# Output node phase (`nodes_out`): seven buffers, a new order of work on the Pool, Vector and Scalar engines, and revised module assertions

A Trainium2 kernel in raw Bass, reviewed for correctness before it was run.

## The reference

~~~python
import numpy as np
import jax
import jax.numpy as jnp
def _softmax(x, axis=-1):
    return jax.nn.softmax(x, axis=axis)
def _gelu(x):
    return jax.nn.gelu(x, approximate=True)
def _silu(x):
    return jax.nn.silu(x)
def _sigmoid(x):
    return jax.nn.sigmoid(x)
def _layernorm(x, axis=-1, eps=1e-05):
    m = jnp.mean(x, axis=axis, keepdims=True)
    v = jnp.var(x, axis=axis, keepdims=True)
    return (x - m) / jnp.sqrt(v + eps)
def _scatter_add(tgt, idx, src, axis=0):
    return tgt.at[idx].add(src)
def _segment_sum(src, seg, n):
    return jax.ops.segment_sum(src, seg, n)
kernel_name = 'mk_gnn_preln_d2_gnn_r32_f23904'
def setup_inputs(seed: int=0):
    np.random.seed(seed)
    _w = jnp.asarray
    def _rec_inputs():
        import jax
        import jax.numpy as jnp
        _gk = jax.random.key(seed)
        x = -0.000202 + 1 * jax.random.normal(jax.random.fold_in(_gk, 1), (50000, 128), jnp.float32)
        src = jax.random.randint(jax.random.fold_in(_gk, 2), (50000,), 0, 50000, jnp.int32)
        dst = jax.random.randint(jax.random.fold_in(_gk, 3), (50000,), 0, 50000, jnp.int32)
        _o = jnp.argsort(dst, stable=True)
        src = src[_o]
        dst = dst[_o]
        return (x, src, dst)
    x, src, dst = _rec_inputs()
    def _L0_gnn_setup():
        import jax, jax.numpy as jnp
        import numpy as np
        N = 50000
        E = 18750
        IN = 128
        H = 4
        C = 32
        B = 3
        NEG_SLOPE = 0.2
        key = jax.random.key(seed)
        ks = jax.random.split(key, 6)
        x = jax.random.normal(ks[0], (N, IN), dtype=jnp.float32)
        edge_index = jax.random.randint(ks[1], (2, E), 0, N)
        coeffs_t = jnp.array([0.25, 0.5, 0.25], dtype=jnp.float32)
        glorot_w = float(np.sqrt(2.0) * np.sqrt(6.0 / (H * C + IN)))
        glorot_a = float(np.sqrt(2.0) * np.sqrt(6.0 / (1 + C)))
        lin_weight = jax.random.uniform(ks[2], (B, H * C, IN), jnp.float32, -glorot_w, glorot_w)
        lin_bias = jnp.zeros((B, H * C), dtype=jnp.float32)
        att_src = jax.random.uniform(ks[3], (B, 1, H, C), jnp.float32, -glorot_a, glorot_a)
        att_dst = jax.random.uniform(ks[4], (B, 1, H, C), jnp.float32, -glorot_a, glorot_a)
        return {'x': x, 'edge_index': edge_index, 'coeffs_t': coeffs_t, 'lin_weight': lin_weight, 'lin_bias': lin_bias, 'att_src': att_src, 'att_dst': att_dst}
    _L0_gnn_all = _L0_gnn_setup()
    _L0_gnn_in = {k: v for k, v in _L0_gnn_all.items() if k in ('coeffs_t', 'lin_weight', 'lin_bias', 'att_src', 'att_dst')}
    del _L0_gnn_all
    def _L1_gnn_setup():
        import jax, jax.numpy as jnp
        import numpy as np
        N_NODES = 50000
        N_EDGES = 25000
        D_IN = 128
        D_OUT = 128
        key = jax.random.key(seed)
        ks = jax.random.split(key, 6)
        x = jax.random.normal(ks[0], (N_NODES, D_IN), dtype=jnp.float32)
        edge_index = jax.random.randint(ks[1], (2, N_EDGES), 0, N_NODES, dtype=jnp.int32)
        s1 = 1.0 / np.sqrt(2 * D_IN)
        s2 = 1.0 / np.sqrt(D_IN)
        W1 = jax.random.normal(ks[2], (2 * D_IN, D_IN), dtype=jnp.float32) * s1
        b1 = jnp.zeros((D_IN,), dtype=jnp.float32)
        W2 = jax.random.normal(ks[3], (D_IN, 1), dtype=jnp.float32) * s2
        b2 = jnp.zeros((1,), dtype=jnp.float32)
        Wl = jax.random.normal(ks[4], (D_IN, D_OUT), dtype=jnp.float32) * s2
        bl = jnp.zeros((D_OUT,), dtype=jnp.float32)
        return {'x': x, 'edge_index': edge_index, 'W1': W1, 'b1': b1, 'W2': W2, 'b2': b2, 'Wl': Wl, 'bl': bl}
    _L1_gnn_all = _L1_gnn_setup()
    _L1_gnn_in = {k: v for k, v in _L1_gnn_all.items() if k in ('W1', 'b1', 'W2', 'b2', 'Wl', 'bl')}
    del _L1_gnn_all
    return {'x': x, 'src': src, 'dst': dst, 'L0_gnn_coeffs_t': _L0_gnn_in['coeffs_t'], 'L0_gnn_lin_weight': _L0_gnn_in['lin_weight'], 'L0_gnn_lin_bias': _L0_gnn_in['lin_bias'], 'L0_gnn_att_src': _L0_gnn_in['att_src'], 'L0_gnn_att_dst': _L0_gnn_in['att_dst'], 'L1_gnn_W1': _L1_gnn_in['W1'], 'L1_gnn_b1': _L1_gnn_in['b1'], 'L1_gnn_W2': _L1_gnn_in['W2'], 'L1_gnn_b2': _L1_gnn_in['b2'], 'L1_gnn_Wl': _L1_gnn_in['Wl'], 'L1_gnn_bl': _L1_gnn_in['bl']}
def reference(x, src, dst, L0_gnn_coeffs_t, L0_gnn_lin_weight, L0_gnn_lin_bias, L0_gnn_att_src, L0_gnn_att_dst, L1_gnn_W1, L1_gnn_b1, L1_gnn_W2, L1_gnn_b2, L1_gnn_Wl, L1_gnn_bl):
    import jax
    import jax.numpy as jnp
    def _L0_gnn_ref(x, edge_index, coeffs_t, lin_weight, lin_bias, att_src, att_dst):
        import jax, jax.numpy as jnp
        import numpy as np
        N = 50000
        E = 18750
        IN = 128
        H = 4
        C = 32
        B = 3
        NEG_SLOPE = 0.2
        W = jnp.einsum('b,boi->oi', coeffs_t, lin_weight)
        bias = jnp.einsum('b,bo->o', coeffs_t, lin_bias)
        a_src = jnp.einsum('b,bqhc->qhc', coeffs_t, att_src)
        a_dst = jnp.einsum('b,bqhc->qhc', coeffs_t, att_dst)
        n = x.shape[0]
        xt = (x @ W.T + bias).reshape(n, H, C)
        alpha_src = jnp.sum(xt * a_src, axis=-1)
        alpha_dst = jnp.sum(xt * a_dst, axis=-1)
        row, col = (edge_index[0], edge_index[1])
        alpha = alpha_src[row] + alpha_dst[col]
        alpha = jax.nn.leaky_relu(alpha, NEG_SLOPE)
        amax = jax.ops.segment_max(alpha, col, num_segments=n)
        ex = jnp.exp(alpha - amax[col])
        denom = jax.ops.segment_sum(ex, col, num_segments=n)
        alpha = ex / (denom[col] + 1e-16)
        msg = xt[row] * alpha[..., None]
        out = jax.ops.segment_sum(msg, col, num_segments=n)
        return out.reshape(n, H * C)
    def _L1_gnn_ref(x, edge_index, W1, b1, W2, b2, Wl, bl):
        import jax, jax.numpy as jnp
        import numpy as np
        N_NODES = 50000
        N_EDGES = 25000
        D_IN = 128
        D_OUT = 128
        row, col = (edge_index[0], edge_index[1])
        n, d = x.shape
        xc = x[row]
        xn = x[col]
        h = jax.nn.relu(xc @ W1[:d] + xn @ W1[d:] + b1)
        mask = jax.nn.sigmoid(h @ W2 + b2)[:, 0]
        seg_sum = jax.ops.segment_sum(mask, row, num_segments=n)
        w = mask / (seg_sum[row] + 1e-09)
        agg = jax.ops.segment_sum(w[:, None] * xn, row, num_segments=n)
        deg = jax.ops.segment_sum(jnp.ones_like(mask), row, num_segments=n)
        out_emb = jnp.where((deg > 0)[:, None], 0.5 * x + 0.5 * agg, x)
        return jax.nn.relu(out_emb @ Wl + bl)
    edge_index = jnp.stack([src, dst])
    h = jnp.maximum(_layernorm(x, axis=-1), 0.0)
    x = x + _L0_gnn_ref(h, edge_index, L0_gnn_coeffs_t, L0_gnn_lin_weight, L0_gnn_lin_bias, L0_gnn_att_src, L0_gnn_att_dst)
    h = jnp.maximum(_layernorm(x, axis=-1), 0.0)
    x = x + _L1_gnn_ref(h, edge_index, L1_gnn_W1, L1_gnn_b1, L1_gnn_W2, L1_gnn_b2, L1_gnn_Wl, L1_gnn_bl)
    return x
_drawn_inputs = setup_inputs
def setup_inputs(seed=0):
    import zlib
    import numpy as np
    out = dict(_drawn_inputs(seed))
    spreads = {'L0_gnn_lin_bias': (0.0, 0.1), 'L1_gnn_b1': (0.0, 2.0), 'L1_gnn_bl': (0.0, 0.1)}
    factors = {'L0_gnn_att_dst': 11.114, 'L1_gnn_W1': 8.0, 'L1_gnn_W2': 8.0}
    for name, (base, spread) in spreads.items():
        noise = np.random.default_rng([zlib.crc32(name.encode()), seed]).standard_normal(out[name].shape)
        drawn = base * np.exp(spread * noise) if base else spread * noise
        out[name] = jnp.asarray(drawn.astype(out[name].dtype))
    for name, factor in factors.items():
        out[name] = (out[name] * factor).astype(out[name].dtype)
    return out
~~~

## The kernel before

This version passed the check below.

Parts that the change does not touch are left out, as marked.

~~~python
import concourse.bass as bass
from concourse import mybir
from contextlib import ExitStack
F32 = mybir.dt.float32
I32 = mybir.dt.int32
ALU = mybir.AluOpType
ACT = mybir.ActivationFunctionType
AX = mybir.AxisListType
P = 128
N = 50000
E = 50000
D = 128
HEADS = 4
CH = D // HEADS
SLICES = 3
EPS = 1e-5
SLOPE = 0.2
BIG = 1e38
EC = 14
T = 2 * EC * -(-E // (P * 2 * EC))
ECHUNKS = T // EC
SLOTS = EC + 1
PAD_DST = P * T - 1
SKIP = 1 << 17
LAST_FULL = (P - 1) * T
REST = E - LAST_FULL
NC = 10
NB = 5
NB_OUT = 6
NCHUNKS = N // (P * NC)
TAIL = N - NCHUNKS * P * NC
NGROUP = 3
NGROUPS = -(-NC // NGROUP)
assert ECHUNKS % 2 == 0 and NGROUPS % 2 == 0
assert 0 < T - NCHUNKS * NC <= NGROUP and (NCHUNKS - 2 + NB) * NC + NC <= T + 2 * EC + NC
XT = D + HEADS
XD = D + HEADS
PAIR = 2 * D
AGG = D + 2
RADIX = max(P, T)
def wait_past(eng, sem, value):
    if isinstance(value, int) and value <= 0:
        return
    eng.wait_ge(sem, value)
def wait_apart(eng, past, sem, value):
    wait_past(eng, sem, value)
    if not isinstance(value, int):
        eng.sem_inc(past, 1)
class Chunk:
    def __init__(self, c, buf, turn, parts=P, tiles=NC):
        self.c, self.buf, self.turn, self.parts, self.tiles = c, buf, turn, parts, tiles
    def rows(self, table, cols):
        if self.parts == P:
            part = table[bass.ds(self.c * (P * NC), P * NC), cols]
        else:
            part = table[NCHUNKS * P * NC:N, cols]
        return part.rearrange("(p j) f -> p j f", p=self.parts)
    def group(self, g):
        return self.c * NGROUPS + g, g % 2, g * NGROUP, min(NGROUP, self.tiles - g * NGROUP)
    def groups(self):
        return -(-self.tiles // NGROUP)
def groups_of(*chunks):
    return range(max(ch.groups() if ch else 0 for ch in chunks))
def uses(buf, buffers):
    return len(range(buf, NCHUNKS + 1, buffers))
def node_chunks(eng, body, lead, buffers):
    def at(c):
        if 0 <= c < NCHUNKS:
            return Chunk(c, c % buffers, c // buffers)
        return Chunk(c, c % buffers, c // buffers, parts=TAIL, tiles=1) if c == NCHUNKS else None
    turns = (NCHUNKS - lead) // buffers
    for c in range(-lead, buffers):
        body(*(at(c + i) for i in range(lead + 1)))
    with eng.Fori(1, turns) as k:
        for h in range(buffers):
            body(*(Chunk(buffers * k + (h + i), (h + i) % buffers, k + (h + i) // buffers) for i in range(lead + 1)))
    for c in range(buffers * turns, NCHUNKS + 1):
        body(*(at(c + i) for i in range(lead + 1)))
def edge_chunks(eng, body):
    body(0, 0, 0)
    body(1, 1, 0)
    with eng.Fori(1, ECHUNKS // 2) as k:
        body(2 * k, 0, k)
        body(2 * k + 1, 1, k)
class Mem:
    def __init__(self, nc, ctx):
        self.nc, self.ctx = nc, ctx
    def sb(self, name, shape, dt=F32):
        return self.ctx.enter_context(self.nc.sbuf_tensor(name, shape, dt))
    def ps(self, name, banks=1):
        return self.ctx.enter_context(self.nc.psum_tensor(name, [P, 512 * banks], F32))
    def sem(self, name):
        return self.ctx.enter_context(self.nc.semaphore(name))
    def sems(self, name, n):
        return [self.sem(f"{name}{i}") for i in range(n)]
class Const:
    def __init__(self, m):
        self.ident = m.sb("ident", [P, P])
        self.ones = m.sb("ones", [P, P])
        self.before = m.sb("before", [P, P])
        self.upto = m.sb("upto", [P, P])
        self.proj = m.sb("proj", [P, D + 2 * HEADS])
        self.proj_bias = m.sb("proj_bias", [P, D + 2 * HEADS])
        self.w1_src = m.sb("w1_src", [P, D])
        self.w1_dst = m.sb("w1_dst", [P, D])
        self.b1 = m.sb("b1", [P, D])
        self.w2 = m.sb("w2", [P, D])
        self.b2 = m.sb("b2", [P, 1])
# ... lines 109 to 127 left out
def constants(nc, m, k, coeffs, lin_weight, lin_bias, att_src, att_dst, w1, b1, w2, b2, wl, bl):
# ... lines 129 to 140 left out
    with nc.Block() as block:
# ... lines 142 to 163 left out
        def _(pool):
            wait_apart(pool, k.pool_past, filled, 1)
            nc.gpsimd.affine_select(out=k.ident[:, :], in_=k.ones[:, :], pattern=[[-1, P]], compare_op=ALU.is_equal,
                                    fill=0.0, base=0, channel_multiplier=1).then_inc(drawn, 1)
            nc.gpsimd.affine_select(out=k.before[:, :], in_=k.ones[:, :], pattern=[[1, P]], compare_op=ALU.is_gt,
                                    fill=0.0, base=0, channel_multiplier=-1).then_inc(drawn, 1)
            nc.gpsimd.affine_select(out=k.upto[:, :], in_=k.ones[:, :], pattern=[[-1, P]], compare_op=ALU.is_ge,
                                    fill=0.0, base=0, channel_multiplier=1).then_inc(drawn, 1)
            nc.gpsimd.iota(k.trash[:, :], pattern=[[0, 1]], base=N, channel_multiplier=1,
                           allow_small_or_imprecise_dtypes=True).then_inc(drawn, 1)
            wait_apart(pool, k.pool_past, drawn, 4)
        @block.vector
        def _(v):
# ... lines 177 to 206 left out
def edges_in(nc, m, k, e, src, dst, flag):
# ... lines 208 to 213 left out
    with nc.Block() as block:
# ... lines 215 to 230 left out
        def _(v):
            v.memset(e.src[:, :], 0)
            v.memset(e.dst[:, :], PAD_DST)
            v.memset(prev[:, :], 0).then_inc(blank, 1)
            v.wait_ge(loaded, 16 * 7)
            v.tensor_copy(e.dst_f[:, :], e.dst[:, :])
            v.tensor_copy(prev_f[:, :], prev[:, :]).then_inc(step, 1)
            v.wait_ge(step, 1)
            v.tensor_tensor(falls[:, :], prev_f[:, :], e.dst_f[:, :], op=ALU.is_gt).then_inc(step, 1)
            v.wait_ge(step, 2)
            v.tensor_reduce(fall[:, :], falls[:, :], AX.X, ALU.max).then_inc(step, 1)
            v.wait_ge(counted, 1)
            v.tensor_copy(flag[:, :], ps_f[0:1, 0:1]).then_inc(step, 1)
# ... lines 244 to 248 left out
def edges_sorted(nc, m, k, e, flag, by_low, by_dst):
# ... lines 250 to 267 left out
    with nc.Block() as block:
        @block.gpsimd
        def _(pool):
            nc.gpsimd.iota(number_i[:, :], pattern=[[1, RADIX]], base=0, channel_multiplier=0).then_inc(numbered, 1)
            with pool.If(pool.value_load(flag[0:1, 0:1], min_val=0, max_val=P) != 0):
                for n, radix, table in passes:
                    with pool.Fori(0, T) as t:
                        wait_apart(pool, k.pool_past, ready, n * T + t + 1)
                        pool.indirect_dma_start(table[:, :], bass.IndirectOffsetOnAxis(at_i[:, 0:1], 0), pair[:, :],
                                                None).then_inc(sent, 16)
                        wait_apart(pool, k.pool_past, sent, 16 * (n * T + t + 1))
                        pool.sem_inc(taken, 1)
        @block.sync
# ... lines 281 to 287 left out
        def _(pe):
            with pe.If(pe.value_load(flag[0:1, 0:1], min_val=0, max_val=P) != 0):
                for n, radix, table in passes:
                    pe.wait_ge(counted, n + 1)
                    pe.matmul(ps_c[:, 0:radix], k.ones[:, :], count[:, 0:radix], start=True, stop=True)
                    pe.matmul(ps_e[:, 0:radix], k.before[:, :], count[:, 0:radix], start=True,
                              stop=True).then_inc(summed, 1)
        @block.vector
        def _(v):
            with v.If(v.value_load(flag[0:1, 0:1], min_val=0, max_val=P) != 0):
# ... lines 298 to 306 left out
                for n, radix, table in passes:
# ... lines 308 to 315 left out
                    with v.Fori(0, T) as t:
                        v.scalar_tensor_tensor(out=count[:, 0:radix], in0=number[:, 0:radix],
                                               scalar=bucket[:, bass.ds(t, 1)], in1=count[:, 0:radix],
                                               op0=ALU.is_equal, op1=ALU.add).then_inc(step, 1)
                        v.wait_ge(step, t + (base + 1))
                    done[0] += T
                    v.sem_inc(counted, 1)
                    v.wait_ge(summed, n + 1)
                    link(v.tensor_copy(scrap[:, 0:radix], ps_c[:, 0:radix]))
                    link(v.tensor_tensor_scan(ends[:, 0:radix], k_ones(k, radix), scrap[:, 0:radix], 0.0,
# ... lines 326 to 329 left out
                    with v.Fori(0, T) as t:
# ... lines 331 to 333 left out
                        v.scalar_tensor_tensor(out=place[:, 0:radix], in0=number[:, 0:radix],
                                               scalar=bucket[:, bass.ds(t, 1)], in1=place[:, 0:radix],
                                               op0=ALU.is_equal, op1=ALU.add).then_inc(step, 1)
                        v.wait_ge(step, 2 * t + (base + 2))
                        v.tensor_copy(at_i[:, :], at[:, :])
                        v.tensor_copy(pair[:, :], pairs[:, bass.ds(t, 1), :].rearrange("p one two -> p (one two)")).then_inc(ready, 1)
# ... lines 340 to 347 left out
def edge_marks(nc, m, k, e, joint):
# ... lines 349 to 354 left out
    with nc.Block() as block:
        @block.vector
        def _(v):
# ... lines 358 to 388 left out
            link(v.tensor_scalar(e.pick_rev[:, 0:T][:, ::-1], src_f[:, :], 2.0, 1.0, op0=ALU.mult, op1=ALU.add))
def norm_stats(v, x, stats, parts, tiles):
    for j in tiles:
        ins = v.bn_stats(stats[0:parts, j, :], x(j))
    return ins
def norm_moments(v, stats, small, step, at, parts, tiles):
    st = stats[0:parts, 0:tiles, :]
    v.wait_ge(step, at + 1)
    v.tensor_tensor(small[0:parts, 0, 0:tiles], st[:, :, 1], st[:, :, 4], op=ALU.add)
    v.tensor_tensor(small[0:parts, 1, 0:tiles], st[:, :, 1], st[:, :, 4], op=ALU.subtract)
    v.tensor_tensor(small[0:parts, 2, 0:tiles], st[:, :, 2], st[:, :, 5], op=ALU.add).then_inc(step, 1)
    v.wait_ge(step, at + 2)
    v.tensor_tensor(small[0:parts, 3, 0:tiles], small[0:parts, 1, 0:tiles], small[0:parts, 1, 0:tiles], op=ALU.mult)
    v.tensor_scalar(small[0:parts, 2, 0:tiles], small[0:parts, 2, 0:tiles], 1.0 / D, None, op0=ALU.mult).then_inc(step, 1)
    v.wait_ge(step, at + 3)
NORM_STEPS = 3
def nodes_in(nc, m, k, e, x, by_src, by_dst, pairs):
# ... lines 406 to 437 left out
    with nc.Block() as block:
        @block.sync
        def _(sp):
            def body(now, _1, _2, _3, coming):
                if coming:
                    wait_apart(sp, k.sp_past, stored[coming.buf], 48 * coming.turn)
                    sp.dma_start(pair_rows[coming.buf][0:coming.parts, 0:coming.tiles, 0:D],
                                 coming.rows(x, slice(0, D))).then_inc(x_in[coming.buf], 16)
                if now:
                    part = (slice(0, now.parts), slice(0, now.tiles))
                    wait_apart(sp, k.sp_past, mul_kept, now.c * NGROUPS + now.groups())
                    for table, rows, width in ((by_src, src_rows, XT), (pairs, pair_rows, PAIR)):
                        sp.dma_start(now.rows(table, slice(0, width)), rows[now.buf][part]).then_inc(stored[now.buf], 16)
                    wait_apart(sp, k.sp_past, e_kept, now.c + 1)
                    sp.dma_start(by_dst[:, bass.ds(now.c * NC, columns(now)), :],
                                 dst_rows[now.buf][:, 0:columns(now), :]).then_inc(stored[now.buf], 16)
            node_chunks(sp, body, lead=4, buffers=NB)
            for h in range(NB):
                wait_apart(sp, k.sp_past, stored[h], 48 * uses(h, NB))
        @block.gpsimd
        def _(pool):
            def body(_0, _1, _2, _3, coming):
                if coming:
                    wait_apart(pool, k.pool_past, indexed, coming.c + 1)
                    wait_apart(pool, k.pool_past, stored[coming.buf], 48 * coming.turn)
                    for j in range(columns(coming)):
                        pool.indirect_dma_start(dst_rows[coming.buf][:, j, 0:D], None, x[:, :],
                                                bass.IndirectOffsetOnAxis(dst_at[coming.buf][:, j:j + 1], 0)
                                                ).then_inc(e_in[coming.buf], 16)
            node_chunks(pool, body, lead=4, buffers=NB)
        @block.vector
        def _(v):
            def indices(c, buf):
                v.tensor_copy(dst_at[buf][:, :], e.dst_pick[:, bass.ds(c * NC, NC)]).then_inc(indexed, 1)
            def statistics(ch):
# ... lines 473 to 476 left out
                for j in range(cols):
                    ins = v.bn_stats(stats[b][:, NC + j, :], dst_rows[b][:, j, 0:D])
                ins.then_inc(moments, 1)
                if not (isinstance(ch.c, int) and ch.c + NB > NCHUNKS):
                    indices(ch.c + NB, b)
                wait_past(v, norm_done, (ch.c - (NB - 1)) * NGROUPS)
                v.wait_ge(moments, 3 * ch.c + 1)
                for p, t in sections(ch):
                    st = stats[b][0:p, t, :]
                    v.tensor_tensor(s[0:p, 0, t], st[:, :, 1], st[:, :, 4], op=ALU.add)
                    v.tensor_tensor(s[0:p, 1, t], st[:, :, 1], st[:, :, 4], op=ALU.subtract)
                    ins = v.tensor_tensor(s[0:p, 2, t], st[:, :, 2], st[:, :, 5], op=ALU.add)
                ins.then_inc(moments, 1)
                v.wait_ge(moments, 3 * ch.c + 2)
                for p, t in sections(ch):
                    v.tensor_tensor(s[0:p, 3, t], s[0:p, 1, t], s[0:p, 1, t], op=ALU.mult)
# ... lines 493 to 627 left out
def attention(nc, m, k, e, by_src, by_dst, pairs, h_rev, sums, joint):
    HALF = EC // 2
# ... lines 630 to 669 left out
    PICKS = 16 * EC
    PUTS = 16 * EC
    STEPS = 13
    with nc.Block() as block:
# ... lines 674 to 850 left out
        def _(pe):
            def chunk(c, b, turn):
                for half in range(2):
                    pe.wait_ge(norm_done, 2 * c + half + 1)
                    wait_past(pe, turn_kept, 2 * c + half - 1)
                    for i in range(HALF):
# ... lines 857 to 865 left out
def joints(nc, m, k, e, x, pairs, h_rev, joint):
    W = D + HEADS
# ... lines 868 to 900 left out
    with nc.Block() as block:
        @block.vector
        def _(v):
# ... lines 904 to 953 left out
            link(v.tensor_scalar(h_put[:, :], edge0[:, :], float(SKIP), None, op0=ALU.add))
            v.wait_ge(summed, 1)
            v.wait_ge(gathered, 32)
            for i in range(2):
# ... lines 958 to 963 left out
                link(v.tensor_tensor(rows[i][:, 0:D], rows[i][:, 0:D], xrow[i][:, 0:D], op=ALU.add))
            norm_stats(v, lambda j: rows[j][:, 0:D], stats, P, range(2)).then_inc(normed_, 1)
            norm_moments(v, stats, small, normed_, 0, P, 2)
            link(v.scalar_tensor_tensor(out=small[:, 4, :], in0=small[:, 3, :], scalar=0.25, in1=small[:, 2, :],
# ... lines 968 to 983 left out
        def _(act):
            act.wait_ge(stage, 1)
            act.activation(fac[:, :, :], fac[:, :, :], ACT.Exp).then_inc(weighed, 1)
            act.wait_ge(stage, 3)
            act.activation(small[:, 5, :], small[:, 4, :], ACT.Sqrt, bias=k.eps[:, :]).then_inc(acts, 1)
            act.wait_ge(stage, 4)
            for i in range(2):
                act.activation(h[i][:, :], rows[i][:, 0:D], ACT.Relu, bias=small[:, 7, i:i + 1],
                               scale=small[:, 6, i:i + 1]).then_inc(h_kept, 1)
        @block.tensor
        def _(pe):
# ... lines 995 to 1005 left out
            for i in range(2):
                for j in range(2):
                    ins = pe.matmul(ps_s[:, i * W:(i + 1) * W], same[j][:, i, :], scaled[:, j, :], start=(j == 0), stop=(j == 1))
            ins.then_inc(summed, 1)
            for i in range(2):
                pe.wait_ge(h_kept, 2)
# ... lines 1012 to 1016 left out
        def _(pool):
            wait_apart(pool, k.pool_past, indexed, 1)
            for i in range(2):
                pool.indirect_dma_start(xrow[i][:, :], None, x[:, :],
                                        bass.IndirectOffsetOnAxis(key_at[i][:, 0:1], 0)).then_inc(gathered, 16)
            wait_apart(pool, k.pool_past, ready, 1)
            for i in range(2):
                pool.indirect_dma_start(pairs[:, :], bass.IndirectOffsetOnAxis(put[i][:, 0:1], 0), rows[i][:, :], None,
                                        bounds_check=N - 1, oob_is_err=False).then_inc(out, 16)
            pool.indirect_dma_start(h_rev.rearrange("p t f -> (p t) f"), bass.IndirectOffsetOnAxis(h_put[:, 0:1], 0),
                                    h[1][:, :], None, bounds_check=P * T - 1, oob_is_err=False).then_inc(out, 16)
            wait_apart(pool, k.pool_past, out, 48)
        @block.sync
        def _(sp):
# ... lines 1031 to 1033 left out
def messages(nc, m, k, e, halves, h_rev, sums):
    TG = 4
    tgroups = [(j, min(TG, EC - j)) for j in range(0, EC, TG)]
    NT = len(tgroups)
    VG = 3
    vgroups = [(j, min(VG, EC - j)) for j in range(0, EC, VG)]
    NV = len(vgroups)
# ... lines 1041 to 1072 left out
    STEPS = 3 + NT
    PER = EC // 2
# ... lines 1075 to 1083 left out
    with nc.Block() as block:
        @block.gpsimd
        def _(pool):
# ... lines 1087 to 1089 left out
            def add(c, b, j):
                wait_apart(pool, k.pool_past, added[j % 2], 16 * (PER * c + j // 2))
                pool.indirect_dma_start(sums[j % 2][:, :], bass.IndirectOffsetOnAxis(at_out[b][:, j:j + 1], 0),
                                        out[b][:, j, :], None, compute_op=ALU.add).then_inc(added[j % 2], 16)
            def chunk(c, b, ahead=True):
                if ahead:
                    wait_apart(pool, k.pool_past, ready, c + 3)
                    pick(b, 0)
                wait_apart(pool, k.pool_past, v_kept, NV * c + NV)
                wait_apart(pool, k.pool_past, to_done, c + 1)
                for j in range(EC):
                    add(c, b, j)
                    if ahead and j + 1 < EC:
                        pick(b, j + 1)
            for b in range(2):
                wait_apart(pool, k.pool_past, ready, b + 1)
                for j in range(EC):
                    pick(b, j)
# ... lines 1108 to 1114 left out
            for b in range(2):
                wait_apart(pool, k.pool_past, added[b], 16 * PER * ECHUNKS)
        @block.sync
        def _(sp):
            def chunk(c, b, turn):
                wait_apart(sp, k.sp_past, ends_in, c - 1)
                sp.dma_start(h_in[b][:, :, :], h_rev[:, bass.ds(c * EC, EC), :]).then_inc(landed[b], 16)
            edge_chunks(sp, chunk)
        @block.vector
        def _(v):
# ... lines 1125 to 1145 left out
            def chunk(c, b, turn, after=True):
                base = c * STEPS
                def at(n):
                    v.wait_ge(step, base + n)
                wait_past(v, scanned, c)
                v.wait_ge(ends_in, c + 1)
# ... lines 1152 to 1158 left out
                v.tensor_scalar(once[:, :], cnt[b][:, :], 1.0, None, op0=ALU.is_equal)
                v.tensor_scalar(less[:, :], keys[b][:, :], k.trash[:, :], None, op0=ALU.subtract).then_inc(step, 1)
                at(2)
                v.tensor_tensor(to_f[:, :], once[:, :], less[:, :], op=ALU.mult).then_inc(step, 1)
# ... lines 1163 to 1191 left out
        def _(act):
            def spread(c, b, turn):
                act.wait_ge(landed[b], 16 * (turn + 1))
                wait_past(act, scanned, c)
                act.activation(ends[:, :, 1:SLOTS].rearrange("p f j -> p j f"), h_in[b][:, :, :], ACT.Copy).then_inc(ends_in, 1)
# ... lines 1197 to 1199 left out
            def chunk(c, b, turn, after=True):
# ... lines 1201 to 1208 left out
                wait_past(act, msg_done, c)
                act.activation(mask[:, :], logit[:, :], ACT.Sigmoid, bias=k.b2[:, :]).then_inc(masked, 1)
                if not (isinstance(c, int) and c < 2):
                    for table in range(2):
# ... lines 1213 to 1233 left out
                    wait_past(pe, turn_kept, NT * c + g - 1)
                    for i in range(n):
                        ins = pe.transpose(ps_t[g % 2][:, i * P:(i + 1) * P], xn[b][:, :, 1 + j + i], k.ident[:, :])
                    ins.then_inc(turn_done, 1)
                pe.wait_ge(scanned, c + 1)
                turn_over(0)
                for g, (j, n) in enumerate(tgroups):
                    if g + 1 < NT:
                        turn_over(g + 1)
                    pe.wait_ge(turn_kept, NT * c + g + 1)
                    wait_past(pe, q_kept, NT * c + g - 1)
                    for i in range(n):
                        ins = pe.matmul(ps_q[g % 2][:, i * D:(i + 1) * D], turned[g % 2][:, i, :], k.w1_dst[:, :], start=True, stop=True)
                    ins.then_inc(q_done, 1)
                    if g == 1 and after:
                        rows_of_keys(c + 1, 1 - b)
                pe.wait_ge(msg_done, c + 1)
                for g, (j, n) in enumerate(vgroups):
                    q = NV * c + g
                    wait_past(pe, v_kept, q - 1)
                    for i in range(n):
                        ins = pe.matmul(ps_v[(NV * b + g) % 2][:, i * AGG:(i + 1) * AGG], same[b][:, j + i, :], msg[:, j + i, :], start=True, stop=True)
                    ins.then_inc(v_done, 1)
            chunks_but_last(pe, chunk)
def nodes_out(nc, m, k, pairs, sums, out):
    x1 = [m.sb(f"no_x{i}", [P, NC, D]) for i in range(NB_OUT)]
    sum_a = [m.sb(f"no_a{i}", [P, NC, AGG]) for i in range(NB_OUT)]
    sum_b = [m.sb(f"no_b{i}", [P, NC, AGG]) for i in range(NB_OUT)]
    mixed = [m.sb(f"no_mixed{i}", [P, NC, D]) for i in range(NB_OUT)]
    turned = [m.sb(f"no_turned{i}", [P, NGROUP, P]) for i in range(2)]
    stats = [m.sb(f"no_stats{i}", [P, NC, 6]) for i in range(NB_OUT)]
    small = [m.sb(f"no_small{i}", [P, 12, NC]) for i in range(NB_OUT)]
    ps_t = [m.ps(f"no_ps_t{i}") for i in range(2)]
    ps_y = [m.ps(f"no_ps_y{i}") for i in range(2)]
    landed = m.sems("no_landed", NB_OUT)
    stored = m.sems("no_stored", NB_OUT)
    moments, varied, rooted, scaled, biased, norm_done = (m.sem("no_moments"), m.sem("no_varied"), m.sem("no_rooted"),
                                                          m.sem("no_scaled"), m.sem("no_biased"), m.sem("no_norm_done"))
    summed, step, mixed_done, turn_done, turn_kept, mul_done, y_done, clipped, res_done = (
        m.sem("no_summed"), m.sem("no_step"), m.sem("no_mixed_done"), m.sem("no_turn_done"), m.sem("no_turn_kept"),
        m.sem("no_mul_done"), m.sem("no_y_done"), m.sem("no_clipped"), m.sem("no_res_done"))
    STEPS = 3
    with nc.Block() as block:
        @block.sync
        def _(sp):
            def body(now, _1, _2, _3, _4, coming):
                if coming:
                    wait_apart(sp, k.sp_past, stored[coming.buf], 16 * coming.turn)
                    for to, table, width in ((x1, pairs, D), (sum_a, sums[0], AGG), (sum_b, sums[1], AGG)):
                        sp.dma_start(to[coming.buf][0:coming.parts, 0:coming.tiles, :],
                                     coming.rows(table, slice(0, width))).then_inc(landed[coming.buf], 16)
                if now:
                    wait_apart(sp, k.sp_past, res_done, now.c + 1)
                    sp.dma_start(now.rows(out, slice(0, D)), x1[now.buf][0:now.parts, 0:now.tiles, :]).then_inc(stored[now.buf], 16)
            node_chunks(sp, body, lead=5, buffers=NB_OUT)
            for h in range(NB_OUT):
                wait_apart(sp, k.sp_past, stored[h], 16 * uses(h, NB_OUT))
        @block.gpsimd
        def _(pool):
            def body(now, _1, _2, _3, soon):
                if now:
                    p, n, r = now.parts, now.tiles, x1[now.buf]
                    wait_apart(pool, k.pool_past, clipped, now.c + 1)
                    pool.tensor_tensor(r[0:p, 0:n, :], sum_a[now.buf][0:p, 0:n, 0:D], r[0:p, 0:n, :],
                                       op=ALU.add).then_inc(res_done, 1)
                if soon:
                    p, n, a = soon.parts, soon.tiles, sum_a[soon.buf]
                    wait_apart(pool, k.pool_past, landed[soon.buf], 48 * (soon.turn + 1))
                    pool.tensor_tensor(a[0:p, 0:n, :], a[0:p, 0:n, :], sum_b[soon.buf][0:p, 0:n, :], op=ALU.add).then_inc(summed, 1)
            node_chunks(pool, body, lead=4, buffers=NB_OUT)
        @block.vector
        def _(v):
            def stats_of(ch, g):
                q, b, j, n = ch.group(g)
                ins = norm_stats(v, lambda j: x1[ch.buf][0:ch.parts, j, :], stats[ch.buf], ch.parts, range(j, j + n))
                if g == ch.groups() - 1:
                    ins.then_inc(moments, 1)
            def mix(ch, g):
                p, s = ch.parts, small[ch.buf]
                q, b, j0, n = ch.group(g)
                for j in range(j0, j0 + n):
                    ins = v.scalar_tensor_tensor(out=mixed[ch.buf][0:p, j, :], in0=sum_a[ch.buf][0:p, j, 0:D],
                                                 scalar=s[0:p, 10, j:j + 1], in1=mixed[ch.buf][0:p, j, :], op0=ALU.mult,
                                                 op1=ALU.add)
                ins.then_inc(mixed_done, 1)
            def finish(ch, g):
                q, b, j, n = ch.group(g)
                v.wait_ge(mul_done, q + 1)
                v.tensor_tensor(sum_a[ch.buf][0:ch.parts, j:j + n, 0:D],
                                ps_y[b][0:ch.parts, 0:n * D].rearrange("p (j f) -> p j f", j=n),
                                k.bl[0:ch.parts, :].unsqueeze(1).to_broadcast([ch.parts, n, D]), op=ALU.add).then_inc(y_done, 1)
            def scales(ch):
                p, n, s, a = ch.parts, ch.tiles, small[ch.buf], sum_a[ch.buf]
                base = ch.c * STEPS
                norm_moments(v, stats[ch.buf], s, moments, NORM_STEPS * ch.c, p, n)
                v.scalar_tensor_tensor(out=s[0:p, 4, 0:n], in0=s[0:p, 3, 0:n], scalar=0.25, in1=s[0:p, 2, 0:n],
                                       op0=ALU.mult, op1=ALU.add).then_inc(varied, 1)
                v.wait_ge(summed, ch.c + 1)
                v.tensor_scalar(s[0:p, 8, 0:n], a[0:p, 0:n, D], 1e-9, 2.0, op0=ALU.add, op1=ALU.mult)
                v.tensor_scalar(s[0:p, 11, 0:n], a[0:p, 0:n, D + 1], 1.0, -0.5, op0=ALU.min, op1=ALU.mult).then_inc(step, 1)
                v.wait_ge(step, base + 1)
                v.reciprocal(s[0:p, 10, 0:n], s[0:p, 8, 0:n])
                v.tensor_scalar(s[0:p, 9, 0:n], s[0:p, 11, 0:n], 1.0, None, op0=ALU.add).then_inc(step, 1)
                v.wait_ge(rooted, ch.c + 1)
                wait_past(v, norm_done, ch.c - (NB_OUT - 1))
                v.reciprocal(s[0:p, 3, 0:n], s[0:p, 5, 0:n]).then_inc(step, 1)
                v.wait_ge(step, base + 3)
                v.tensor_tensor(s[0:p, 6, 0:n], s[0:p, 3, 0:n], s[0:p, 9, 0:n], op=ALU.mult).then_inc(scaled, 1)
                v.wait_ge(scaled, ch.c + 1)
                v.scalar_tensor_tensor(out=s[0:p, 7, 0:n], in0=s[0:p, 0, 0:n], scalar=-0.5, in1=s[0:p, 6, 0:n],
                                       op0=ALU.mult, op1=ALU.mult).then_inc(biased, 1)
            def body(now, next_, soon, coming):
                if coming:
                    v.wait_ge(landed[coming.buf], 48 * (coming.turn + 1))
                if next_:
                    v.wait_ge(norm_done, next_.c + 1)
                for g in groups_of(now, next_, coming):
                    if coming and g < coming.groups():
                        stats_of(coming, g)
                    if next_ and g < next_.groups():
                        mix(next_, g)
                    if now and g < now.groups():
                        finish(now, g)
                if coming:
                    scales(coming)
            node_chunks(v, body, lead=3, buffers=NB_OUT)
        @block.scalar
        def _(act):
            def turn(ch, g):
                p = ch.parts
                q, b, j, n = ch.group(g)
                act.wait_ge(turn_done, q + 1)
                wait_past(act, mul_done, q - 1)
                act.activation(turned[b][:, 0:n, 0:p], ps_t[b][:, 0:n * P].rearrange("p (j f) -> p j f", j=n)[:, :, 0:p],
                               ACT.Copy).then_inc(turn_kept, 1)
            def clip(ch):
                y = sum_a[ch.buf][0:ch.parts, 0:ch.tiles, 0:D]
                act.wait_ge(y_done, ch.c * NGROUPS + ch.groups())
                act.activation(y, y, ACT.Relu).then_inc(clipped, 1)
            def norm(ch, g):
                p, s = ch.parts, small[ch.buf]
                q, b, j0, n = ch.group(g)
                for j in range(j0, j0 + n):
                    ins = act.activation(mixed[ch.buf][0:p, j, :], x1[ch.buf][0:p, j, :], ACT.Relu,
                                         bias=s[0:p, 7, j:j + 1], scale=s[0:p, 6, j:j + 1])
                if g == ch.groups() - 1:
                    ins.then_inc(norm_done, 1)
            def body(prev, now, _2, soon, coming):
                if soon:
                    act.wait_ge(biased, soon.c + 1)
                    wait_past(act, turn_done, (soon.c - (NB_OUT - 1)) * NGROUPS)
                for g in groups_of(prev, now, soon):
                    if now and g < now.groups():
                        turn(now, g)
                    if soon and g < soon.groups():
                        norm(soon, g)
                    if prev and g == 0:
                        clip(prev)
                if coming:
                    p, n, s = coming.parts, coming.tiles, small[coming.buf]
                    act.wait_ge(varied, coming.c + 1)
                    act.activation(s[0:p, 5, 0:n], s[0:p, 4, 0:n], ACT.Sqrt, bias=k.eps[0:p, :]).then_inc(rooted, 1)
            node_chunks(act, body, lead=4, buffers=NB_OUT)
        @block.tensor
        def _(pe):
            def multiply(ch, g):
                p = ch.parts
                q, b, j, n = ch.group(g)
                pe.wait_ge(turn_kept, q + 1)
                wait_past(pe, y_done, q - 1)
                for i in range(n):
                    y = ps_y[b][0:p, i * D:(i + 1) * D]
                    ins = pe.matmul(y, turned[b][:, i, 0:p], k.wl[:, :], start=True, stop=True)
                ins.then_inc(mul_done, 1)
            def turn_over(ch, g):
                p = ch.parts
                q, b, j, n = ch.group(g)
                pe.wait_ge(mixed_done, q + 1)
                wait_past(pe, turn_kept, q - 1)
                for i in range(n):
                    ins = pe.transpose(ps_t[b][:, i * P:i * P + p], mixed[ch.buf][0:p, j + i, :], k.ident[0:p, 0:p])
                ins.then_inc(turn_done, 1)
            def body(now, next_):
                if not now:
                    turn_over(next_, 0)
                    return
                for g in range(now.groups()):
                    if g + 1 < now.groups():
                        turn_over(now, g + 1)
                    elif next_:
                        turn_over(next_, 0)
                    multiply(now, g)
            node_chunks(pe, body, lead=1, buffers=NB_OUT)
def program(nc, x, src, dst, coeffs, lin_weight, lin_bias, att_src, att_dst, w1, b1, w2, b2, wl, bl, out):
    def scratch(name, shape, dt=F32):
        return nc.dram_tensor(name, shape, dt, kind="Internal").ap()
    by_src = scratch("by_src", [N, XT])
    by_dst = scratch("by_dst", [P, T, XD])
    pairs = scratch("node_pairs", [N, PAIR])
    h_rev = scratch("h_rev", [P, T, D])
    sums = [scratch(f"sums{i}", [P * T, AGG]) for i in range(2)]
    by_low, by_key = (scratch(name, [P * T, 2], I32) for name in ("edges_by_low", "edges_by_dst"))
    with ExitStack() as outer:
        shared = Mem(nc, outer)
        k = Const(shared)
        e = Edges(shared)
        flag = shared.sb("unsorted", [1, 1], I32)
        joint = {"head": shared.sb("head_state", [P, D + 2 * HEADS]), "tail": shared.sb("tail_state", [P, D + 2 * HEADS]),
                 "head_len": shared.sb("head_len", [P, 1])}
        def run(part, *args):
            with ExitStack() as ctx:
                part(nc, Mem(nc, ctx), k, *args)
# ... lines 1446 to 1454 left out
_INS = ['x', 'src', 'dst', 'L0_gnn_coeffs_t', 'L0_gnn_lin_weight', 'L0_gnn_lin_bias', 'L0_gnn_att_src', 'L0_gnn_att_dst',
        'L1_gnn_W1', 'L1_gnn_b1', 'L1_gnn_W2', 'L1_gnn_b2', 'L1_gnn_Wl', 'L1_gnn_bl']
def kernel(**inputs):
# ... lines 1458 to 1463 left out
    for name in _INS:
        a = _np.ascontiguousarray(inputs[name])
        arrays[f"in_{name}_dram"] = a
        args.append(nc.dram_tensor(f"in_{name}_dram", a.shape, _mybir.dt.from_np(a.dtype), kind="ExternalInput").ap())
    out = nc.dram_tensor("out_0_dram", (N, D), _mybir.dt.float32, kind="ExternalOutput").ap()
# ... lines 1469 to 1472 left out
~~~

## The change

The change aims to shorten the last node phase by removing the serial chain of small Vector operations at the end of every chunk. `scales` is cut into five parts, four of which are placed between the mix and finish groups, and the Scalar engine's square root moves into its group loop so that its result is ready when Vector needs it. Pool now adds the two partial sums for a coming chunk before it finishes an old one. A seventh buffer gives the loads more slack.

~~~diff
--- before.py
+++ after.py
@@ -25,15 +25,16 @@
 LAST_FULL = (P - 1) * T
 REST = E - LAST_FULL
 NC = 10
 NB = 5
-NB_OUT = 6
+NB_OUT = 7
 NCHUNKS = N // (P * NC)
 TAIL = N - NCHUNKS * P * NC
 NGROUP = 3
 NGROUPS = -(-NC // NGROUP)
-assert ECHUNKS % 2 == 0 and NGROUPS % 2 == 0
-assert 0 < T - NCHUNKS * NC <= NGROUP and (NCHUNKS - 2 + NB) * NC + NC <= T + 2 * EC + NC
+assert ECHUNKS % 2 == 0 and NGROUPS == 4
+assert 0 < T - NCHUNKS * NC <= NGROUP
+assert ((NCHUNKS - 2) // NB * NB + 2 + NB) * NC <= T + 2 * EC
 XT = D + HEADS
 XD = D + HEADS
 PAIR = 2 * D
 AGG = D + 2
@@ -58,10 +59,8 @@
     def group(self, g):
         return self.c * NGROUPS + g, g % 2, g * NGROUP, min(NGROUP, self.tiles - g * NGROUP)
     def groups(self):
         return -(-self.tiles // NGROUP)
-def groups_of(*chunks):
-    return range(max(ch.groups() if ch else 0 for ch in chunks))
 def uses(buf, buffers):
     return len(range(buf, NCHUNKS + 1, buffers))
 def node_chunks(eng, body, lead, buffers):
     def at(c):
@@ -1275,32 +1274,33 @@
     STEPS = 3
     with nc.Block() as block:
         @block.sync
         def _(sp):
-            def body(now, _1, _2, _3, _4, coming):
+            def body(now, *ahead):
+                coming = ahead[-1]
                 if coming:
                     wait_apart(sp, k.sp_past, stored[coming.buf], 16 * coming.turn)
                     for to, table, width in ((x1, pairs, D), (sum_a, sums[0], AGG), (sum_b, sums[1], AGG)):
                         sp.dma_start(to[coming.buf][0:coming.parts, 0:coming.tiles, :],
                                      coming.rows(table, slice(0, width))).then_inc(landed[coming.buf], 16)
                 if now:
                     wait_apart(sp, k.sp_past, res_done, now.c + 1)
                     sp.dma_start(now.rows(out, slice(0, D)), x1[now.buf][0:now.parts, 0:now.tiles, :]).then_inc(stored[now.buf], 16)
-            node_chunks(sp, body, lead=5, buffers=NB_OUT)
+            node_chunks(sp, body, lead=NB_OUT - 2, buffers=NB_OUT)
             for h in range(NB_OUT):
                 wait_apart(sp, k.sp_past, stored[h], 16 * uses(h, NB_OUT))
         @block.gpsimd
         def _(pool):
-            def body(now, _1, _2, _3, soon):
+            def body(now, _1, _2, _3, coming):
+                if coming:
+                    p, n, a = coming.parts, coming.tiles, sum_a[coming.buf]
+                    wait_apart(pool, k.pool_past, landed[coming.buf], 48 * (coming.turn + 1))
+                    pool.tensor_tensor(a[0:p, 0:n, :], a[0:p, 0:n, :], sum_b[coming.buf][0:p, 0:n, :], op=ALU.add).then_inc(summed, 1)
                 if now:
                     p, n, r = now.parts, now.tiles, x1[now.buf]
                     wait_apart(pool, k.pool_past, clipped, now.c + 1)
                     pool.tensor_tensor(r[0:p, 0:n, :], sum_a[now.buf][0:p, 0:n, 0:D], r[0:p, 0:n, :],
                                        op=ALU.add).then_inc(res_done, 1)
-                if soon:
-                    p, n, a = soon.parts, soon.tiles, sum_a[soon.buf]
-                    wait_apart(pool, k.pool_past, landed[soon.buf], 48 * (soon.turn + 1))
-                    pool.tensor_tensor(a[0:p, 0:n, :], a[0:p, 0:n, :], sum_b[soon.buf][0:p, 0:n, :], op=ALU.add).then_inc(summed, 1)
             node_chunks(pool, body, lead=4, buffers=NB_OUT)
         @block.vector
         def _(v):
             def stats_of(ch, g):
@@ -1321,42 +1321,56 @@
                 v.wait_ge(mul_done, q + 1)
                 v.tensor_tensor(sum_a[ch.buf][0:ch.parts, j:j + n, 0:D],
                                 ps_y[b][0:ch.parts, 0:n * D].rearrange("p (j f) -> p j f", j=n),
                                 k.bl[0:ch.parts, :].unsqueeze(1).to_broadcast([ch.parts, n, D]), op=ALU.add).then_inc(y_done, 1)
-            def scales(ch):
+            def scales(ch, part):
                 p, n, s, a = ch.parts, ch.tiles, small[ch.buf], sum_a[ch.buf]
-                base = ch.c * STEPS
-                norm_moments(v, stats[ch.buf], s, moments, NORM_STEPS * ch.c, p, n)
-                v.scalar_tensor_tensor(out=s[0:p, 4, 0:n], in0=s[0:p, 3, 0:n], scalar=0.25, in1=s[0:p, 2, 0:n],
-                                       op0=ALU.mult, op1=ALU.add).then_inc(varied, 1)
-                v.wait_ge(summed, ch.c + 1)
-                v.tensor_scalar(s[0:p, 8, 0:n], a[0:p, 0:n, D], 1e-9, 2.0, op0=ALU.add, op1=ALU.mult)
-                v.tensor_scalar(s[0:p, 11, 0:n], a[0:p, 0:n, D + 1], 1.0, -0.5, op0=ALU.min, op1=ALU.mult).then_inc(step, 1)
-                v.wait_ge(step, base + 1)
-                v.reciprocal(s[0:p, 10, 0:n], s[0:p, 8, 0:n])
-                v.tensor_scalar(s[0:p, 9, 0:n], s[0:p, 11, 0:n], 1.0, None, op0=ALU.add).then_inc(step, 1)
-                v.wait_ge(rooted, ch.c + 1)
-                wait_past(v, norm_done, ch.c - (NB_OUT - 1))
-                v.reciprocal(s[0:p, 3, 0:n], s[0:p, 5, 0:n]).then_inc(step, 1)
-                v.wait_ge(step, base + 3)
-                v.tensor_tensor(s[0:p, 6, 0:n], s[0:p, 3, 0:n], s[0:p, 9, 0:n], op=ALU.mult).then_inc(scaled, 1)
-                v.wait_ge(scaled, ch.c + 1)
-                v.scalar_tensor_tensor(out=s[0:p, 7, 0:n], in0=s[0:p, 0, 0:n], scalar=-0.5, in1=s[0:p, 6, 0:n],
-                                       op0=ALU.mult, op1=ALU.mult).then_inc(biased, 1)
+                st = stats[ch.buf][0:p, 0:n, :]
+                if part == 0:
+                    v.wait_ge(moments, 3 * ch.c + 1)
+                    v.tensor_tensor(s[0:p, 0, 0:n], st[:, :, 1], st[:, :, 4], op=ALU.add)
+                    v.tensor_tensor(s[0:p, 1, 0:n], st[:, :, 1], st[:, :, 4], op=ALU.subtract)
+                    v.tensor_tensor(s[0:p, 2, 0:n], st[:, :, 2], st[:, :, 5], op=ALU.add).then_inc(moments, 1)
+                elif part == 1:
+                    v.wait_ge(moments, 3 * ch.c + 2)
+                    v.tensor_tensor(s[0:p, 3, 0:n], s[0:p, 1, 0:n], s[0:p, 1, 0:n], op=ALU.mult)
+                    v.tensor_scalar(s[0:p, 2, 0:n], s[0:p, 2, 0:n], 1.0 / D, None, op0=ALU.mult).then_inc(moments, 1)
+                    v.wait_ge(summed, ch.c + 1)
+                    v.tensor_scalar(s[0:p, 8, 0:n], a[0:p, 0:n, D], 1e-9, 2.0, op0=ALU.add, op1=ALU.mult)
+                    v.tensor_scalar(s[0:p, 11, 0:n], a[0:p, 0:n, D + 1], 1.0, -0.5, op0=ALU.min, op1=ALU.mult).then_inc(step, 1)
+                elif part == 2:
+                    v.wait_ge(moments, 3 * ch.c + 3)
+                    v.scalar_tensor_tensor(out=s[0:p, 4, 0:n], in0=s[0:p, 3, 0:n], scalar=0.25, in1=s[0:p, 2, 0:n],
+                                           op0=ALU.mult, op1=ALU.add).then_inc(varied, 1)
+                    v.wait_ge(step, STEPS * ch.c + 1)
+                    v.reciprocal(s[0:p, 10, 0:n], s[0:p, 8, 0:n])
+                    v.tensor_scalar(s[0:p, 9, 0:n], s[0:p, 11, 0:n], 1.0, None, op0=ALU.add).then_inc(step, 1)
+                elif part == 3:
+                    v.wait_ge(rooted, ch.c + 1)
+                    wait_past(v, norm_done, ch.c - (NB_OUT - 1))
+                    v.reciprocal(s[0:p, 3, 0:n], s[0:p, 5, 0:n]).then_inc(step, 1)
+                else:
+                    v.wait_ge(step, STEPS * ch.c + 3)
+                    v.tensor_tensor(s[0:p, 6, 0:n], s[0:p, 3, 0:n], s[0:p, 9, 0:n], op=ALU.mult).then_inc(scaled, 1)
+                    v.wait_ge(scaled, ch.c + 1)
+                    v.scalar_tensor_tensor(out=s[0:p, 7, 0:n], in0=s[0:p, 0, 0:n], scalar=-0.5, in1=s[0:p, 6, 0:n],
+                                           op0=ALU.mult, op1=ALU.mult).then_inc(biased, 1)
             def body(now, next_, soon, coming):
                 if coming:
                     v.wait_ge(landed[coming.buf], 48 * (coming.turn + 1))
+                    for g in range(coming.groups()):
+                        stats_of(coming, g)
                 if next_:
                     v.wait_ge(norm_done, next_.c + 1)
-                for g in groups_of(now, next_, coming):
-                    if coming and g < coming.groups():
-                        stats_of(coming, g)
+                for g in range(NGROUPS):
                     if next_ and g < next_.groups():
                         mix(next_, g)
+                    if coming:
+                        scales(coming, g)
                     if now and g < now.groups():
                         finish(now, g)
                 if coming:
-                    scales(coming)
+                    scales(coming, NGROUPS)
             node_chunks(v, body, lead=3, buffers=NB_OUT)
         @block.scalar
         def _(act):
             def turn(ch, g):
@@ -1365,8 +1379,12 @@
                 act.wait_ge(turn_done, q + 1)
                 wait_past(act, mul_done, q - 1)
                 act.activation(turned[b][:, 0:n, 0:p], ps_t[b][:, 0:n * P].rearrange("p (j f) -> p j f", j=n)[:, :, 0:p],
                                ACT.Copy).then_inc(turn_kept, 1)
+            def root(ch):
+                p, n, s = ch.parts, ch.tiles, small[ch.buf]
+                act.wait_ge(varied, ch.c + 1)
+                act.activation(s[0:p, 5, 0:n], s[0:p, 4, 0:n], ACT.Sqrt, bias=k.eps[0:p, :]).then_inc(rooted, 1)
             def clip(ch):
                 y = sum_a[ch.buf][0:ch.parts, 0:ch.tiles, 0:D]
                 act.wait_ge(y_done, ch.c * NGROUPS + ch.groups())
                 act.activation(y, y, ACT.Relu).then_inc(clipped, 1)
@@ -1381,19 +1399,17 @@
             def body(prev, now, _2, soon, coming):
                 if soon:
                     act.wait_ge(biased, soon.c + 1)
                     wait_past(act, turn_done, (soon.c - (NB_OUT - 1)) * NGROUPS)
-                for g in groups_of(prev, now, soon):
+                for g in range(NGROUPS):
                     if now and g < now.groups():
                         turn(now, g)
                     if soon and g < soon.groups():
                         norm(soon, g)
-                    if prev and g == 0:
+                    if prev and g == 1:
                         clip(prev)
-                if coming:
-                    p, n, s = coming.parts, coming.tiles, small[coming.buf]
-                    act.wait_ge(varied, coming.c + 1)
-                    act.activation(s[0:p, 5, 0:n], s[0:p, 4, 0:n], ACT.Sqrt, bias=k.eps[0:p, :]).then_inc(rooted, 1)
+                    if coming and g == 2:
+                        root(coming)
             node_chunks(act, body, lead=4, buffers=NB_OUT)
         @block.tensor
         def _(pe):
             def multiply(ch, g):
~~~

## The check

The check is the build for the chip, then a run in the instruction-level simulator with its race detector on. The run must end, and the outputs must be finite and agree with the reference within bounds. The ways it can end:

A. it passes
B. a data race: two accesses to the same memory (SBUF, PSUM or DRAM) that nothing orders, a PSUM bank conflict among them
C. a semaphore race: a wait that different increments can meet, or an increment or clear that is not ordered with a wait and can change what the wait sees
D. deadlock or hang: instructions wait on each other for ever, whether the build finds the cycle, the simulator stops, or the run times out
E. NaN or inf turns up in an output or on the way
F. wrong values: finite, but they differ from the reference by more than the check allows
G. a read of memory that was never written or still holds another tile's data, or an access out of bounds
H. the build refuses the kernel: no space, an operand or instruction that the hardware rules do not allow, or a check of the builder such as low-precision accumulation
I. the chip stops the program with an error

## The review, before the run

Numbers: NCHUNKS is 39 with an 80-row tail as chunk 39, T is 392, and NGROUPS is 4. The new assertions hold: T minus 390 is 2, and (35+2+5)*10 = 420 against 392+28 = 420.

**Deadlock, the main risk, because waits now sit inside interleaved loops.** Trip t runs as follows.
- Vector: stats(t+3), wait norm_done(t+1), then per g: mix(t+1,g), scales(t+3,g), finish(t,g). The last scales part comes at the end.
- Scalar: wait biased(t+3), then per g: turn(t+1,g), norm(t+3,g). clip(t) is at g=1 and root(t+4) at g=2.

Scalar trip t-1 holds root(t+3), which needs `varied` from Vector trip t, part 2. Vector reaches that after finish(t,0) and finish(t,1). Those need turn(t,0) and turn(t,1), which Scalar issues at g=0 and g=1, before root.

finish(t,2) needs turn(t,2), which also precedes root. Part 3 waits `rooted`, already produced. finish(t,3) needs turn(t,3), which follows root without needing Vector again. PE's turn_over(t+1,0) ahead of multiply(t,3) needs only mix(t+1,0), done at g=0, and turn(t,2). No cycle.

clip(t-1) at g=1 needs all of finish(t-1), and Scalar trip t-1 opens by waiting for `biased`, issued after those finishes.

Pool trip t adds chunk t+4 first. That load is issued in SP trip t-1, behind res_done(t-2), which Pool has already given. Vector's wait for summed(t+3) is met by Pool trip t-1, behind only clip(t-2).

**Fill and drain.** root(0) runs in Scalar trip -4, when every other argument is None. `for g in range(NGROUPS)` always reaches g=1 and g=2, so clip(39) and root(39) run although the tail has one group. `scales(coming, g)` is not gated by group count, so the tail gets all five parts.

**Increment counts.** `moments` rises three times per chunk (last stats group, parts 0 and 1), with waits at 3c+1, 3c+2 and 3c+3. `step` rises in parts 1, 2 and 3, with waits at 3c+1 and 3c+3. Chunk c finishes before chunk c+1 begins, so neither count mixes chunks. The tail adds one to `y_done`; clip waits for 157.

**Buffer reuse with seven.**
- SP: loading t+5 reuses the buffer of t-2, stored three lines of program order earlier; `16 * coming.turn` matches. Final counts from `uses` are 6 for buffers 0 to 4 and 5 for 5 and 6.
- `small` rows 6 and 7: `wait_past(v, norm_done, ch.c - (NB_OUT - 1))` covers chunk c-7 before part 4 writes.
- `small` row 3: the part 2 read precedes `varied`; the part 3 write follows `rooted`.
- `mixed`: turn_done of (c-6)*4 covers every transpose of c-7.
- `sum_a`, `sum_b`, `x1`: res_done follows clipped, which follows finish and norm, so the reload is ordered after all readers.
- `landed`: both waiters pass before the next turn's loads can start.

**Same-engine read after write.** Each split part begins with the wait that its inputs need. mix reads row 10 and the summed `sum_a` two trips after scales waited for them.

**PSUM.** Bank alternation and the q-1 waits are unchanged, and q parity still equals g parity.

**Loop bounds.** SP's loop ends at chunk 27 and loads up to 32. Pool and Scalar reach 38 and Vector 37, so no loop body sees the tail.

**Space.** One buffer takes 21,360 bytes per partition, seven take 149,520, and `turned` takes 3,072. About 153 KB leaves some 60 KB of the 208 KiB that the Trainium skill's SBUF page gives as usable. The visible constants and edge arrays look well below that.

**Numerics.** The arithmetic is the same, only moved. Restricted tail slices read nothing unwritten.

**Least trusted.** The removed helper `groups_of` could still be called in the part of `nodes_in` left out. That part and the full `Edges` allocation cannot be read here. Among visible lines, the root and `rooted` pairing is the tightest, and it closes.

Chances: A 89%, B 2%, C 1%, D 3%, E 0.5%, F 1%, G 0.5%, H 2.5%, I 0.5%.

Forecast: A

## The result

The version passed the check.

## Which parts matter

Each of these was run through the same check:

- the change without its part at lines 1288 to 1293 (from `node_chunks(sp, body, lead=5, buffers=NB_OUT)`) of the kernel before: deadlocked ("DeadlockException: Deadlock detected! / simulate(): machine quiescent with 60 timeline(s) still parked — deadlock: /   core 0 I-7701: parked on SemWait { wait: SyncWait { sync_type: semaphore, id: 250, ant_name: Some("no_res_done"), wait_mode: sem_ge_imm, wait_value: Some(1), wait_reg: None }, receive_overhead_ns: 0 }")

## Why

The risk lies in cross-engine waits moved inside interleaved loops. Each trip below is named by its first argument, t.

**The `rooted` pairing.** In code order, Scalar trip t-1 runs `turn(t,0)` and `turn(t,1)`, then `turn(t,2)`, then `if coming and g == 2: root(coming)` for chunk t+3, then `turn(t,3)`. Vector trip t runs finish(t,0), finish(t,1), then part 2 of `scales`, which increments `varied`, then finish(t,2), part 3 with its wait on `rooted`, and finish(t,3).

Scalar's root waits for `varied`. Vector reaches that increment after two finishes, whose turns stand before root. Vector's wait on `rooted` is met by root, which waits for nothing later in Vector, so there is no cycle. With `g == 0` in place of `g == 2`, finish(t,1) would need `turn(t,1)` standing behind root, and root would need `varied` standing behind finish(t,1): a deadlock (not run).

**Fill and drain.** `for g in range(NGROUPS)` replaces `groups_of`. In Scalar trip -4 only `coming` exists, so `groups_of(prev, now, soon)` would give an empty range and `root(0)` would never run. In the last trip only `prev` exists, as the one-group tail, so `if prev and g == 1` would never be reached. `scales(coming, g)` has no group gate, so the tail also gets every part. The short loop kept with the new conditions would have hung (not run).

**Counts.** `moments` rises three times per chunk: last statistics group, part 0, part 1. The waits are 3c+1, 3c+2 and 3c+3. `step` rises in parts 1, 2 and 3, and the waits are `STEPS * ch.c + 1` and `+ 3`. Vector finishes one chunk's parts before it starts the next chunk's.

**Pool's add.** In `nodes_out` the only increment of `summed` is on the Pool add, now under `if coming:`. Vector waits on it in part 1. Pool trip t-1 adds chunk t+3 behind its wait for clip(t-2), which does not depend on Vector trip t.

The run with a part left out bears on this place. By line numbers, 1288 to 1293 of the kernel before end at `def body(now, _1, _2, _3, soon):`. The part thus covers the new `if coming:` add, while the deletion of the old `if soon:` add lies outside it. Read so, no Pool add remains and `summed` never rises.

In code order, Vector then stops in part 1 of chunk 0, ahead of `varied`. Scalar stops in root(0), ahead of clip(0). Pool waits for `clipped` ahead of its first `res_done`, and SP, having loaded chunk 5, waits for `res_done` at 1. The message names that last wait. On that reading the run shows that the add is needed; it does not show that adding before finishing is needed. The SP lead stayed 5 either way, since `NB_OUT - 2` is 5.

**Seven buffers.** SP trip t loads chunk t+5 into the buffer of t-2, under `stored[coming.buf], 16 * coming.turn`. `norm_done, ch.c - (NB_OUT - 1)` guards `small` rows 6 and 7, and `(soon.c - (NB_OUT - 1)) * NGROUPS` on `turn_done` guards `mixed`. All follow `NB_OUT`. A literal 5 left from six buffers in either of the last two waits would ask for one chunk more than reuse needs.

**Not settled.** No run isolates the position of root, the split of `scales`, the buffer count or the revised assertions. Nothing shown gives the time saved.

## On a chip

The pass does not show that the phase is faster on a chip. The Trainium skill's SBUF page says that a Vector instruction with two SBUF inputs and a GpSimd instruction that reads SBUF exclude each other, and both kinds can run side by side here, so the new order may gain less than intended.

## The review in hindsight

The forecast was right. The deciding step was the placement of root against the turns: "Those need turn(t,0) and turn(t,1), which Scalar issues at g=0 and g=1, before root." The fill and drain check was the second one that mattered, because the full group range is what lets root(0) and clip(39) run.

Two sentences are loose. "Part 3 waits `rooted`, already produced" overstates: Scalar issues root after `turn(t,2)` and may still be working when Vector arrives. What the code guarantees is that root needs nothing later from Vector.

"stored three lines of program order earlier" should say that the store was issued two trips earlier on SP. Neither changes a conclusion. The doubt over `groups_of` in lines left out is closed by the pass, since a remaining call would have failed the build.

## What to carry to other kernels

When a serial chain is cut up and placed inside interleaved loops, write each engine's trip in code order and check that every wait is met by an increment that stands behind nothing later on the waiting engine. Check the first and last trips separately: a loop length taken from some of the chunks can drop work now keyed to a fixed group number. When work is moved within an engine's body, confirm that exactly one copy remains, since a run that by its line numbers had no Pool add left deadlocked, and the message named a semaphore several links away.
